# A change to a kernel

A Trainium2 kernel in raw Bass. Each change is traced through the code before it is run; then its result is given, and at the end why.

## The reference

~~~python
import numpy as np
import jax
import jax.numpy as jnp
def _softmax(x, axis=-1):
    return jax.nn.softmax(x, axis=axis)
def _gelu(x):
    return jax.nn.gelu(x, approximate=True)
def _silu(x):
    return jax.nn.silu(x)
def _sigmoid(x):
    return jax.nn.sigmoid(x)
def _layernorm(x, axis=-1, eps=1e-05):
    m = jnp.mean(x, axis=axis, keepdims=True)
    v = jnp.var(x, axis=axis, keepdims=True)
    return (x - m) / jnp.sqrt(v + eps)
def _scatter_add(tgt, idx, src, axis=0):
    return tgt.at[idx].add(src)
def _segment_sum(src, seg, n):
    return jax.ops.segment_sum(src, seg, n)
kernel_name = 'mk_adaln_d1_jaxref_r4_b2df3d'
def setup_inputs(seed: int=0):
    np.random.seed(seed)
    _w = jnp.asarray
    def _L0_attn_setup():
        import jax, jax.numpy as jnp
        import numpy as np
        EMBED = 256
        HEADS = 16
        HEAD_DIM = EMBED // HEADS
        RANK = 8
        ALPHA = 16
        SCALE_LORA = ALPHA / RANK
        def _lora_linear(x, W, b, A, B):
            return x @ W.T + b + SCALE_LORA * (x @ A.T @ B.T)
        key = jax.random.key(seed)
        ks = jax.random.split(key, 17)
        d = {'x': jax.random.normal(ks[0], (2, 512, EMBED), dtype=jnp.float32)}
        names = ['q', 'k', 'v', 'o']
        i = 1
        for n in names:
            d[f'W{n}'] = jax.random.normal(ks[i], (EMBED, EMBED), dtype=jnp.float32) * 0.02
            i += 1
            d[f'b{n}'] = jnp.zeros((EMBED,), dtype=jnp.float32)
            d[f'A{n}'] = jax.random.normal(ks[i], (RANK, EMBED), dtype=jnp.float32) * 0.02
            i += 1
            d[f'B{n}'] = jax.random.normal(ks[i], (EMBED, RANK), dtype=jnp.float32) * 0.02
            i += 1
        return d
    _L0_attn_in = _L0_attn_setup()
    def _L0_ffn_setup():
        import jax, jax.numpy as jnp
        import numpy as np
        B, S, H, F, E = (1, 512, 256, 512, 8)
        def _swiglu(x, wg, wu, wd):
            return jax.nn.silu(x @ wg.T) * (x @ wu.T) @ wd.T
        key = jax.random.key(seed)
        ks = jax.random.split(key, 8)
        sc = 1.0 / np.sqrt(H)
        scf = 1.0 / np.sqrt(F)
        return {'hidden_states': jax.random.normal(ks[0], (B, S, H), jnp.float32), 'gate_w': jax.random.normal(ks[1], (E, H), jnp.float32) * sc, 'shared_gate': jax.random.normal(ks[2], (F, H), jnp.float32) * sc, 'shared_up': jax.random.normal(ks[3], (F, H), jnp.float32) * sc, 'shared_down': jax.random.normal(ks[4], (H, F), jnp.float32) * scf, 'r_gate': jax.random.normal(ks[5], (E, F, H), jnp.float32) * sc, 'r_up': jax.random.normal(ks[6], (E, F, H), jnp.float32) * sc, 'r_down': jax.random.normal(ks[7], (E, H, F), jnp.float32) * scf}
    _L0_ffn_in = _L0_ffn_setup()
    _L0_c = _w((lambda *s: np.random.randn(*s).astype(np.float32) * 0.05)(2, 256))
    _L0_wmod = _w((lambda *s: np.random.randn(*s).astype(np.float32) * 0.05)(256, 6 * 256) * 256 ** (-0.5))
    _d = {'L0_attn_x': _L0_attn_in['x'], 'L0_attn_Wq': _L0_attn_in['Wq'], 'L0_attn_bq': _L0_attn_in['bq'], 'L0_attn_Aq': _L0_attn_in['Aq'], 'L0_attn_Bq': _L0_attn_in['Bq'], 'L0_attn_Wk': _L0_attn_in['Wk'], 'L0_attn_bk': _L0_attn_in['bk'], 'L0_attn_Ak': _L0_attn_in['Ak'], 'L0_attn_Bk': _L0_attn_in['Bk'], 'L0_attn_Wv': _L0_attn_in['Wv'], 'L0_attn_bv': _L0_attn_in['bv'], 'L0_attn_Av': _L0_attn_in['Av'], 'L0_attn_Bv': _L0_attn_in['Bv'], 'L0_attn_Wo': _L0_attn_in['Wo'], 'L0_attn_bo': _L0_attn_in['bo'], 'L0_attn_Ao': _L0_attn_in['Ao'], 'L0_attn_Bo': _L0_attn_in['Bo'], 'L0_ffn_gate_w': _L0_ffn_in['gate_w'], 'L0_ffn_shared_gate': _L0_ffn_in['shared_gate'], 'L0_ffn_shared_up': _L0_ffn_in['shared_up'], 'L0_ffn_shared_down': _L0_ffn_in['shared_down'], 'L0_ffn_r_gate': _L0_ffn_in['r_gate'], 'L0_ffn_r_up': _L0_ffn_in['r_up'], 'L0_ffn_r_down': _L0_ffn_in['r_down'], 'L0_c': _L0_c, 'L0_wmod': _L0_wmod}
    _x0 = _d['L0_attn_x']
    _d['L0_attn_x'] = jax.random.normal(jax.random.fold_in(jax.random.key(seed), 1), (2, 2048, 256), dtype=_x0.dtype)
    del _x0
    return _d
def reference(L0_attn_x, L0_attn_Wq, L0_attn_bq, L0_attn_Aq, L0_attn_Bq, L0_attn_Wk, L0_attn_bk, L0_attn_Ak, L0_attn_Bk, L0_attn_Wv, L0_attn_bv, L0_attn_Av, L0_attn_Bv, L0_attn_Wo, L0_attn_bo, L0_attn_Ao, L0_attn_Bo, L0_ffn_gate_w, L0_ffn_shared_gate, L0_ffn_shared_up, L0_ffn_shared_down, L0_ffn_r_gate, L0_ffn_r_up, L0_ffn_r_down, L0_c, L0_wmod):
    def _L0_attn_ref(x, Wq, bq, Aq, Bq, Wk, bk, Ak, Bk, Wv, bv, Av, Bv, Wo, bo, Ao, Bo):
        import jax, jax.numpy as jnp
        import numpy as np
        EMBED = 256
        HEADS = 16
        HEAD_DIM = EMBED // HEADS
        RANK = 8
        ALPHA = 16
        SCALE_LORA = ALPHA / RANK
        def _lora_linear(x, W, b, A, B):
            return x @ W.T + b + SCALE_LORA * (x @ A.T @ B.T)
        N, S, _ = x.shape
        Q = _lora_linear(x, Wq, bq, Aq, Bq).reshape(N, S, HEADS, HEAD_DIM)
        K = _lora_linear(x, Wk, bk, Ak, Bk).reshape(N, S, HEADS, HEAD_DIM)
        V = _lora_linear(x, Wv, bv, Av, Bv).reshape(N, S, HEADS, HEAD_DIM)
        energy = jnp.einsum('nqhd,nkhd->nhqk', Q, K) / jnp.sqrt(jnp.float32(HEAD_DIM))
        attn = jax.nn.softmax(energy, axis=-1)
        out = jnp.einsum('nhqk,nkhd->nqhd', attn, V).reshape(N, S, EMBED)
        return _lora_linear(out, Wo, bo, Ao, Bo)
    def _L0_ffn_ref(hidden_states, gate_w, shared_gate, shared_up, shared_down, r_gate, r_up, r_down):
        import jax, jax.numpy as jnp
        import numpy as np
        B, S, H, F, E = (1, 512, 256, 512, 8)
        def _swiglu(x, wg, wu, wd):
            return jax.nn.silu(x @ wg.T) * (x @ wu.T) @ wd.T
        b, s, h = hidden_states.shape
        x = hidden_states.reshape(-1, h)
        shared_out = _swiglu(x, shared_gate, shared_up, shared_down)
        logits = x @ gate_w.T
        top_id = jnp.argmax(logits, axis=-1)
        score = jax.nn.sigmoid(jnp.max(logits, axis=-1))
        xs = x * score[:, None]
        def body(acc, ws):
            wg, wu, wd, e = ws
            xe = jnp.where((top_id == e)[:, None], xs, 0.0)
            return (acc + _swiglu(xe, wg, wu, wd), None)
        acc0 = jnp.zeros_like(x)
        routed_out, _ = jax.lax.scan(body, acc0, (r_gate, r_up, r_down, jnp.arange(E)))
        return (shared_out + routed_out).reshape(b, s, h)
    x = L0_attn_x
    mod = (_silu(L0_c) @ L0_wmod).reshape(L0_c.shape[0], 6, 1, -1)
    sa, ca, ga, sb, cb, gb = (mod[:, 0], mod[:, 1], mod[:, 2], mod[:, 3], mod[:, 4], mod[:, 5])
    ga = (2 * (ga >= 0) - 1) * jnp.maximum(jnp.abs(ga), 0.25)
    gb = (2 * (gb >= 0) - 1) * jnp.maximum(jnp.abs(gb), 0.25)
    h = _layernorm(x, axis=-1) * (1 + ca) + sa
    x = x + ga * _L0_attn_ref(h, L0_attn_Wq, L0_attn_bq, L0_attn_Aq, L0_attn_Bq, L0_attn_Wk, L0_attn_bk, L0_attn_Ak, L0_attn_Bk, L0_attn_Wv, L0_attn_bv, L0_attn_Av, L0_attn_Bv, L0_attn_Wo, L0_attn_bo, L0_attn_Ao, L0_attn_Bo)
    h = _layernorm(x, axis=-1) * (1 + cb) + sb
    x = x + gb * _L0_ffn_ref(h, L0_ffn_gate_w, L0_ffn_shared_gate, L0_ffn_shared_up, L0_ffn_shared_down, L0_ffn_r_gate, L0_ffn_r_up, L0_ffn_r_down)
    return x
_drawn_inputs = setup_inputs
def setup_inputs(seed=0):
    import zlib
    import numpy as np
    out = dict(_drawn_inputs(seed))
    spreads = {'L0_attn_bq': (0.0, 0.8),
     'L0_attn_bk': (0.0, 2.0),
     'L0_attn_bv': (0.0, 0.755),
     'L0_attn_bo': (0.0, 0.758)}
    factors = {'L0_attn_Wq': 8.0,
     'L0_attn_Aq': 8.0,
     'L0_attn_Bq': 8.0,
     'L0_attn_Wk': 8.0,
     'L0_attn_Ak': 8.0,
     'L0_attn_Bk': 8.0,
     'L0_attn_Wv': 8.0,
     'L0_attn_Av': 8.0,
     'L0_attn_Bv': 8.0,
     'L0_attn_Wo': 6.094,
     'L0_attn_Ao': 8.0,
     'L0_attn_Bo': 8.0}
    for name, (base, spread) in spreads.items():
        noise = np.random.default_rng([zlib.crc32(name.encode()), seed]).standard_normal(out[name].shape)
        drawn = base * np.exp(spread * noise) if base else spread * noise
        out[name] = jnp.asarray(drawn.astype(out[name].dtype))
    for name, factor in factors.items():
        out[name] = (out[name] * factor).astype(out[name].dtype)
    return out
~~~

## The kernel

This version passes the check below. Parts that the changes do not touch are left out, as marked.

~~~python
from contextlib import ExitStack
import numpy as np
import concourse.bass as bass
from concourse import mybir
F32 = mybir.dt.float32
BF16 = mybir.dt.bfloat16
U32 = mybir.dt.uint32
ALU = mybir.AluOpType
ACT = mybir.ActivationFunctionType
AX = mybir.AxisListType
P = 128
B, S, D = 2, 2048, 256
H, DH = 16, 16
R = 8
LORA_SCALE = 2.0
F, E = 512, 8
T = B * S
HALF = D // P
FC = F // P
CH = 512
NCH = T // CH
CPB = S // CH
TPC = CH // P
NT = T // P
KT = S // P
NH = B * H
NTILE = NT + E - 1
NSLOT = NTILE * P
ZERO = 3
EPS = 1e-5
AHEAD = 2
HROWS = 4 * DH
LROWS = 2 * DH
# ... lines 34 to 47 stand in the diff
def wait(eng, semaphore, n):
    if not isinstance(n, int) or n > 0:
        eng.wait_ge(semaphore, n)
class Region:
    def __init__(self, nc, start, end):
        self.nc, self.at, self.end = nc, start, end
    def __call__(self, name, shape, dt=F32):
        size = int(np.prod(shape[1:])) * (2 if dt == BF16 else 4)
        t = self.nc.alloc_sbuf_tensor_at(name, shape, dt, offset=self.at)
        self.at += -(-size // 32) * 32
        assert self.at <= self.end, name
        return t
class Steps:
    def __init__(self, eng, sem):
        self.eng, self.sem, self.count, self.loop = eng, sem, 0, None
    def __call__(self, ins):
        ins.then_inc(self.sem, 1)
        self.count += 1
        self.eng.wait_ge(self.sem, self.count if self.loop is None else self.loop + self.count)
    def turns(self, index, per):
        self.loop, self.first = index * per, self.count
# ... lines 69 to 74 stand in the diff
    with ExitStack() as ctx:
        def sem(name):
            return ctx.enter_context(nc.semaphore(name))
        ps = ctx.enter_context(nc.psum_tensor("ps", [P, 8, 512], F32))
        def scratch(name, shape, dt=F32):
            return nc.dram_tensor(name, shape, dt, kind="Internal").ap()
        qk_dram = scratch("qk_parts", (2, 3, B * D, S), BF16)
        o_dram = scratch("head_out", (NH, P, CH))
        rl_dram = scratch("inverse_sums", (NH * CPB, CH))
# ... lines 84 to 86 left out
        xs_dram = scratch("sorted_in", (NSLOT, XW))
        top = nc.sbuf_usable_end // 32 * 32
        queries_at = top - NB * 2 * 2 * HS
# ... lines 90 to 92 left out
        ident = held("ident", [P, P])
# ... lines 94 to 96 left out
        rowmod = held("rowmod", [P, B, 4, D])
# ... lines 98 to 102 left out
        zero_row = held("zero_row", [P, XW])
# ... lines 104 to 107 left out
        r = Region(nc, stage_at, experts_at)
        v_all = r("v_all", [P, NT, D])
        order = ((NH - 2) % NB, (NH - 3) % NB, (NH - 1) % NB)
        vs = {n: r(f"vs{n}", [P, KT, 32]) for n in order[:2]}
        k_high, k_low = {}, {}
        for n in order:
            k_high[n], k_low[n] = r(f"k_high{n}", [P, S], BF16), r(f"k_low{n}", [P, S], BF16)
        vs[order[2]] = r(f"vs{order[2]}", [P, KT, 32])
        mb = buffers("mb", [KT, 2, P], BF16, r, NB)
# ... lines 117 to 123 stand in the diff
        q_low = buffers("q_low", [P, HS], BF16, r, NB)
        r = Region(nc, experts_at, queries_at)
        cT = r("cT", [P, HALF, B])
# ... lines 127 to 136 left out
        gtmp_at = r.at
        x_t = buffers("x_t", [P, TPC, D], F32, r)
        xn = buffers("xn", [P, TPC, D], F32, r)
        hT = buffers("hT", [P, HALF, CH], F32, r)
        qf = buffers("qf", [P, CH], F32, r, UQ)
        parts = buffers("parts", [P, 3, CH], BF16, r, UQ)
# ... lines 143 to 148 stand in the diff
        loA = r("loA", [R, 4, D])
        loB = r("loB", [R, 4, D])
        r = Region(nc, experts_at, top)
        rgT = r("rgT", [P, E, HALF, F])
        ruT = r("ruT", [P, E, HALF, F])
        rdT = r("rdT", [P, E, FC, D])
        late_at = experts_at - 4 * (P + NT * E)
        r = Region(nc, late_at, experts_at)
        before = r("before", [P, P])
# ... lines 158 to 236 left out
        s_stack = [sem(f"s_stack{p}") for p in range(NB)]
        s_rows = sem("s_rows")
        s_ones = sem("s_ones")
# ... lines 240 to 245 stand in the diff
        s_exp_free = sem("s_exp_free")
        s_prob_free = sem("s_prob_free")
        s_head = sem("s_head")
        s_hstore = sem("s_hstore")
        s_expert = sem("s_expert")
        s_zero = sem("s_zero")
# ... lines 252 to 301 left out
        def hold(eng):
            eng.sem_inc(s_hold, 1)
# ... lines 304 to 307 left out
        rows = lambda dram, t, n: dram[bass.ds(t * P, n * P), :].rearrange("(t p) d -> p t d", p=P)
# ... lines 309 to 311 left out
        def moments(dve, step, g, u, nth):
            dve.wait_ge(s_x[u], 16 * (nth + 1))
# ... lines 314 to 320 left out
        def normalize(dve, step, g, u):
            dve.wait_ge(s_std, g + 1)
            step(dve.reciprocal(std[:], std[:]))
            wait(dve, s_xn_free, g - 1)
# ... lines 325 to 328 left out
        def setup_sync(sp):
            for dst, src in first_loads[:-1]:
                sp.dma_start(dst[:], src).then_inc(s_const, 16)
            sp.dma_start(wT[:], io["wT"]).then_inc(s_wT, 16)
            sp.dma_start(x_t[1][:], rows(io["x"], TPC, TPC)).then_inc(s_x[1], 16)
            dst, src = first_loads[-1]
            sp.dma_start(dst[:], src).then_inc(s_bv, 16)
            sp.wait_ge(s_norm, 1)
            sp.dma_start(x_t[0][:], rows(io["x"], 2 * TPC, TPC)).then_inc(s_x[0], 16)
            sp.dma_start(wmod[:, :, 512:], io["wmod"][:, :, 512:]).then_inc(s_wrow, 16)
        def setup_scalar(act):
            act.dma_start(x_t[0][:], rows(io["x"], 0, TPC)).then_inc(s_x[0], 16)
            act.dma_start(wmod[:, :, 0:512], io["wmod"][:, :, 0:512]).then_inc(s_wmod, 16)
# ... lines 342 to 360 left out
        def setup_vector(dve, step):
# ... lines 362 to 364 left out
            dve.sem_inc(s_eps, 1)
# ... lines 366 to 372 left out
            for m in range(4):
                dst = wqkv[:, m] if m < 3 else woT[:]
                w = dve.scalar_tensor_tensor(dst.rearrange("p k d -> p (k d)"), ps[:, 4 + m, :], LORA_SCALE,
                                             wT[:, m].rearrange("p k d -> p (k d)"), ALU.mult, ALU.add)
            w.then_inc(s_weff, 1)
            dve.wait_ge(s_mcol, 1)
            step(dve.tensor_copy(colmod[:].rearrange("p v k b -> p (v k b)"), ps[:, 2, 0:2 * HALF * B]))
            dve.tensor_scalar(colmod[:, 1], colmod[:, 1], 1.0, None, ALU.add).then_inc(s_colmod, 1)
            moments(dve, step, 1, 1, 0)
# ... lines 382 to 397 stand in the diff
        def project_sync(sp):
            def load(g, u):
                sp.dma_start(x_t[u][:], rows(io["x"], g * TPC, TPC)).then_inc(s_x[u], 16)
            def store(g, b, j):
                for o in range(UQ):
                    half = o % 2
                    sp.wait_ge(s_qf_free, UQ + UQ * g + o + 1)
                    dst = qk_dram[o // 2].rearrange("s (b c) t -> c s b t", b=B)
                    sp.dma_start(dst[half * P:(half + 1) * P, :, bass.ds(b, 1), bass.ds(j * CH, CH)].squeeze(2),
# ... lines 407 to 415 left out
            for o in range(UQ):
                sp.wait_ge(s_parts[o], 16 * (CPB + 1))
# ... lines 418 to 421 left out
            for dst, src in late_loads:
                sp.dma_start(dst[:], src).then_inc(s_late, 16)
            store(CPB + 1, 1, 1)
            stack(sp, (0, 2))
            for dst, name in ((wgT, "wgT"), (wuT, "wuT"), (wdT, "wdT")):
                sp.dma_start(dst[:], io[name]).then_inc(s_shared, 16)
            for g in range(CPB + 2, NCH):
                store(g, 1, g % CPB)
        BESIDE = {CPB: 2, CPB + 1: 8, CPB + 2: 11, CPB + 3: PAIRS - 21}
        def units_beside(g):
            if g not in BESIDE:
                return iter(()), [0] * 7
            first = sum(n for c, n in BESIDE.items() if c < g)
            n = BESIDE[g]
            share = [0, 0, 0, 0, 0, 0, n] if g == CPB else [n * (i + 1) // 7 - n * i // 7 for i in range(7)]
# ... lines 437 to 443 stand in the diff
                for k in range(HALF):
                    for t in range(TPC):
                        mm = pe.transpose(ps[:, k, t * P:(t + 1) * P], xn[u][:, t, k * P:(k + 1) * P], ident[:])
# ... lines 447 to 461 left out
            def chunk(g, u):
                static = isinstance(g, int)
                units, share = units_beside(g if static else None)
# ... lines 465 to 481 left out
        def project_scalar(act):
            act.sem_inc(s_qbank_free, AHEAD)
            for o in range(UQ):
                act.sem_inc(s_parts[o], 16)
            act.wait_ge(s_colmod, 1)
            def modulate(g, u, b):
                act.wait_ge(s_xn_free, g + 1)
                wait(act, s_v, 1 + 2 * (g - 1))
# ... lines 490 to 493 left out
            def take(g, o):
                bank, scale = 2 + o % 2, 0.25 if o < 2 else 1.0
# ... lines 496 to 501 left out
            def middle(g, o):
                act.wait_ge(s_rest, UQ * g + o + 1)
                act.copy(parts[o][:, 1, :], rest[o][:]).then_inc(s_mid, 1)
# ... lines 505 to 518 left out
            with act.Fori(0, CPB // 2) as i:
                for u in range(2):
                    chunk(2 * i + u, u, (2 * i + u + 1) // CPB, True, True)
            for g in range(CPB, NCH):
                chunk(g, g % 2, 1, g + 1 < NCH, g + 2 < NCH)
# ... lines 524 to 530 stand in the diff
                                  ps[:, 7, :].rearrange("p (c d) -> p c d", d=D),
                                  bv_row[:].unsqueeze(1).to_broadcast([P, 2, D]), ALU.add).then_inc(s_vbank_free, 1)
            def chunk(g, u, nth, more2):
                units, share = units_beside(g if isinstance(g, int) else None)
# ... lines 535 to 541 stand in the diff
                v(g, 0)
                beside(3)
                if more2:
                    normalize(dve, step, g + 2, u)
# ... lines 546 to 548 left out
            with dve.Fori(0, CPB // 2) as i:
# ... lines 550 to 555 left out
        def project_gpsimd(pool, step):
# ... lines 557 to 561 left out
            pool.sem_inc(s_rows, 1)
            pool.sem_inc(s_qf_free, UQ)
            def remainder(g, o):
                pool.wait_ge(s_qbank_free, AHEAD + UQ * g + o + 1)
                pool.tensor_tensor(rest[o][:], qf[o][:], parts[o][:, 0, :], ALU.subtract).then_inc(s_rest, 1)
            def last_part(g, o):
                pool.wait_ge(s_mid, UQ * g + o + 1)
                pool.tensor_tensor(parts[o][:, 2, :], rest[o][:], parts[o][:, 1, :],
                                   ALU.subtract).then_inc(s_qf_free, 1)
# ... lines 571 to 579 left out
        num = lambda h: NB * h[0] + h[1]
        nth = lambda h: h[0] + h[1] // NB
        buf = lambda h: h[1] % NB
        plus = lambda h, k: (h[0], h[1] + k)
        def sum_halves(b):
            n, w = P // 2, CH // 2
            pairs = slice(b * n, (b + 1) * n)
# ... lines 587 to 593 left out
        def store_inverse(sp, b):
            sp.wait_ge(s_rl, b + 1)
            for src, pairs, cols in sum_halves(b):
                sp.dma_start(rl_dram[pairs, cols], src).then_inc(s_rlst, 16)
        def invert(dve, b):
            mine = sums[:, b * CH // 2:(b + 1) * CH // 2]
            dve.wait_ge(s_sums, 32 * (b + 1))
            dve.reciprocal(mine, mine).then_inc(s_rl, 1)
        def stack(sp, h):
            p = buf(h)
            mine = bass.ds(num(h) * DH, DH)
            q_parts, k_parts = qk_dram[0], qk_dram[1]
            for u in range(2):
                first, cols = u * HROWS, slice(u * HS, (u + 1) * HS)
                for part in range(2):
                    at = slice(first + part * 2 * DH, first + (part + 1) * 2 * DH)
                    sp.dma_start(q_high[p][at, :], q_parts[0:2, mine, cols]).then_inc(s_stack[p], 16)
                    sp.dma_start(k_high[p][at, :], k_parts[part:part + 1].to_broadcast([2, B * D, S])[:, mine, :]
                                 ).then_inc(s_stack[p], 16)
                for n, (q_part, k_part) in enumerate(((2, 0), (0, 2))):
                    at = slice(first + n * DH, first + (n + 1) * DH)
                    sp.dma_start(q_low[p][at, :], q_parts[q_part, mine, cols]).then_inc(s_stack[p], 16)
                    sp.dma_start(k_low[p][at, :], k_parts[k_part, mine, :]).then_inc(s_stack[p], 16)
# ... lines 617 to 625 stand in the diff
                        sp.dma_start(q_low[p][row:row + 1, :].rearrange("a (t c) -> a t c", t=HT),
                                     mb[p][u * HT:(u + 1) * HT, m, :]).then_inc(s_mrows[p], 16)
            def head_store(h):
                sp.wait_ge(s_head, num(h) + 1)
                sp.dma_start(o_dram[bass.ds(num(h), 1)].squeeze(0), head_out[:]).then_inc(s_hstore, 16)
            def turn(h, last):
                if last >= 2:
                    sp.wait_ge(s_score, 2 * KT * num(h))
# ... lines 634 to 640 stand in the diff
            maxima((0, 0))
            maxima((0, 1))
            for n in range(1, NH):
                turn((0, n), NH - 1 - n)
            sp.wait_ge(s_rlst, 32)
            sp.wait_ge(s_prob_free, AHEAD + KT * (NH - 1))
            merge_load(sp, 0, 0, 0, 0)
# ... lines 648 to 678 stand in the diff
            pe.wait_ge(s_vbank_free, 1 + 2 * NCH)
            def scores(h, kt, i):
                p = buf(h)
                if kt == 0 and i == 0:
                    pe.wait_ge(s_mrows[p], 64 * (nth(h) + 2))
                pe.wait_ge(s_exp_free, 2 * KT * num(h) + 2 * kt + i + 1)
                for n, (keys, queries) in enumerate(((k_high[p], q_high[p]), (k_low[p], q_low[p]))):
                    for u in range(2):
                        mine = slice(u * HROWS, u * HROWS + (LROWS + 2 if n else HROWS))
# ... lines 688 to 690 left out
            def weigh(h, kt):
                if kt == 0:
                    pe.wait_ge(s_vs, num(h) + 1)
                    pe.wait_ge(s_head, num(h))
                pe.wait_ge(s_exp_free, AHEAD + 2 * KT * num(h) + 2 * kt + 2)
# ... lines 696 to 698 left out
                mm.then_inc(s_prob_free, 1)
            def turn(h, after):
                for kt in range(1, KT + 1 if after else KT):
                    this = (h, kt) if kt < KT else (plus(h, 1), 0)
                    following = (h, kt + 1) if kt + 1 < KT else (plus(h, 1), kt + 1 - KT)
                    first, who = LEAD + 2 * (kt - 1), plus(h, 1)
                    if first >= PAIRS:
                        first, who = first - PAIRS, plus(h, 2)
                    beside = after >= (1 if who == plus(h, 1) else 2)
# ... lines 708 to 715 stand in the diff
                    if after or kt + 1 < KT:
                        scores(*following, 0)
                if not after:
                    weigh(h, KT - 1)
# ... lines 720 to 723 left out
            for n in range(2 * B):
                for k in range(HALF):
                    mm = pe.matmul(ps[:, n, :], cB[:, k, n // 2, :],
                                   wmod[:, k, (n % 2 + 1) * 512:(n % 2 + 2) * 512], start=(k == 0), stop=(k == 1))
                mm.then_inc(s_mrow, 1)
# ... lines 729 to 772 stand in the diff
            act.sem_inc(s_hstore, 16)
            def exps(n, kt):
                act.wait_ge(s_prob_free, KT * n + kt + 1)
                for half in range(2):
                    act.wait_ge(s_score, 2 * KT * n + 2 * kt + half + 1)
                    act.activation(prob[:, kt % 2, :].rearrange("p (u c n) -> p u c n", u=2, c=2)[:, :, half, :],
                                   ps[:, 2 * half:2 * half + 2, :], ACT.Exp).then_inc(s_exp_free, 1)
            def head_copy(n):
# ... lines 781 to 795 stand in the diff
            pool.tensor_copy(zero_row[:, D:XW], tags[:, NT, :]).then_inc(s_ones, 1)
            pool.wait_ge(s_ones, 1)
            pool.wait_ge(s_vbank_free, 1 + 2 * NCH)
            def stage(h):
# ... lines 800 to 828 stand in the diff
            for k in range(HALF):
                heads = o_dram[bass.ds(b * H + k * (H // HALF), H // HALF)]
                rows_of = heads[:, bass.ds(32 * j, 32), :]
                sp.dma_start(o_in[u][:, k, :], rows_of[:, 0:DH, :]).then_inc(s_oin[u], 16)
                inv = rl_dram.rearrange("(n j) t -> n j t", j=CPB)[bass.ds(b * H + k * (H // HALF), H // HALF)]
                sp.dma_start(l_in[u][:, k, :], inv[:, bass.ds(j, 1), :].to_broadcast(
                    [H // HALF, DH, CH])).then_inc(s_oin[u], 16)
        def merge_load_x(sp, g, u):
            sp.dma_start(x_in[u][:], rows(io["x"], g * TPC, TPC)).then_inc(s_xin[u], 16)
        def merge_sync(sp):
            load = lambda *chunk: merge_load(sp, *chunk)
            def following(g, u, b, j):
                sp.wait_ge(s_op, g + 1)
                load(g + 2, u, b, j)
                sp.wait_ge(s_x1, g + 1)
                merge_load_x(sp, g + 2, u)
                store(g, u)
            def store(g, u):
                sp.wait_ge(s_x1, g + 1)
                sp.dma_start(rows(x1_dram, g * TPC, TPC), x1[u][:]).then_inc(s_x1st[u], 16)
            sp.wait_ge(s_head, NH)
# ... lines 850 to 853 left out
            sp.dma_start(before[:], io["before"]).then_inc(s_before, 16)
# ... lines 855 to 865 left out
        GATE_BANK = (4, 0)
        DOWN_BANK = (6, 2)
        RANK_BANK = 6
        def gate_up(pe, g, fc):
            bank = GATE_BANK[fc % 2]
# ... lines 871 to 876 left out
        def route_ranks(pe):
            pe.wait_ge(s_before, 16)
            pe.wait_ge(s_oh, 1)
            for k, counted in enumerate((before, ones)):
                mm = pe.matmul(ps[:, RANK_BANK, k * NT * E:(k + 1) * NT * E], counted[:],
                               onehot[:].rearrange("p t e -> p (t e)"), start=True, stop=True)
            mm.then_inc(s_rank, 1)
        OUT_BANK = (0, 5)
# ... lines 885 to 891 stand in the diff
                for t in range(TPC):
                    for k in range(HALF):
                        mm = pe.matmul(ps[:, OUT_BANK[u] + t // 2, t % 2 * D:(t % 2 + 1) * D],
# ... lines 895 to 925 left out
            pe.sem_inc(s_gu_free, AHEAD)
# ... lines 927 to 936 left out
        def merge_vector(dve, step):
            def divide(g, u, nth):
                dve.wait_ge(s_oin[u], 64 * (nth + 1))
                dve.tensor_tensor(o_in[u][:], o_in[u][:], l_in[u][:], ALU.mult).then_inc(s_on, 1)
            def residual(g, u, nth, b):
                dve.wait_ge(s_op, g + 1)
                dve.wait_ge(s_x1st[u], 16 * (nth + 1))
# ... lines 944 to 947 left out
                dve.tensor_tensor(x1[u][:], x1[u][:], x_in[u][:], ALU.add).then_inc(s_x1, 1)
# ... lines 949 to 956 left out
            def normalize2(g, u, nth):
                dve.wait_ge(s_std2, g + 1)
                step(dve.reciprocal(std2[:], std2[:]))
                wait(dve, s_h2_free, g - 1)
                dve.wait_ge(s_h2st[u], 16 * (nth + 1))
# ... lines 962 to 965 left out
            for u in range(2):
                dve.sem_inc(s_x1st[u], 16)
                dve.sem_inc(s_h2st[u], 16)
# ... lines 969 to 971 left out
            dve.wait_ge(s_hstore, 16 * (NH + 1))
# ... lines 973 to 988 left out
        def merge_gpsimd(pool, step):
            def bias(g, u, nth, b):
                pool.wait_ge(s_xin[u], 16 * (nth + 1))
                hold(pool)
                pool.tensor_tensor(x_in[u][:], x_in[u][:], gbo[:, bass.ds(b, 1), :].to_broadcast([P, TPC, D]),
                                   ALU.add).then_inc(s_xb, 1)
            def modulate(g, u, b):
# ... lines 996 to 1000 left out
                pool.tensor_tensor(h2[u][:], h2[u][:], rowmod[:, bass.ds(b, 1), 1, :].to_broadcast(
                    [P, TPC, D]), ALU.add).then_inc(s_h2, 1)
# ... lines 1003 to 1013 left out
        def merge_scalar(act):
            act.sem_inc(s_h2T, 1)
            act.sem_inc(s_lg, 1)
# ... lines 1017 to 1019 left out
            def take(g, u):
                act.wait_ge(s_h2, g + 1)
                act.dma_start(rows(h2_dram, g * TPC, TPC), h2[u][:]).then_inc(s_h2st[u], 16)
# ... lines 1023 to 1027 left out
            def take_logits(g):
                act.wait_ge(s_lgp, g + 1)
                act.copy(logits[:, bass.ds(TPC * g, TPC), :].rearrange("p t e -> p (t e)"),
                         ps[:, 7, 0:TPC * E]).then_inc(s_lg, 1)
# ... lines 1032 to 1052 left out
        def shared_hidden(dve, g, u, fc):
            dve.wait_ge(s_silu, FC * g + fc + 1)
            if fc == 0:
                wait(dve, s_y, g - 1)
            dve.tensor_tensor(hid[u][:, fc, :], sgate[fc % 2][:], ps[:, GATE_BANK[fc % 2] + 1, :],
                              ALU.mult).then_inc(s_gu_free, 1)
        def route_vector(dve, step):
# ... lines 1060 to 1085 left out
            need, p, q, at = (segs[:, k, :] for k in range(4))
# ... lines 1087 to 1104 left out
            dve.tensor_scalar(tile_e[:], tile_f[:], float(E - 1), None, ALU.min).then_inc(s_route, 1)
# ... lines 1106 to 1108 left out
        def shared_sync(sp):
# ... lines 1110 to 1113 left out
            def load(g, u):
                sp.dma_start(xr[u][:], rows(x1_dram, g * TPC, TPC)).then_inc(s_xr[u], 16)
            def token_rows(i, u):
                wait(sp, s_scat[u], 16 * i)
                sp.dma_start(sc_x[u][:, 0:D], h2_dram[bass.ds((NSC * i + u) * P, P), :]).then_inc(s_scx[u], 16)
# ... lines 1119 to 1122 left out
            def store(g, u):
                sp.wait_ge(s_x2, g + 2)
                sp.dma_start(rows(x2_dram, g * TPC, TPC), xr[u][:]).then_inc(s_x2st[u], 16)
# ... lines 1126 to 1140 left out
        def scatter_gpsimd(pool, step):
            pool.wait_ge(s_route, 1)
            pool.wait_ge(s_sig, 1)
            pool.wait_ge(s_zero, 16 * (NTILE // ZERO + 1))
# ... lines 1145 to 1157 left out
        def shared_tensor(pe):
            def down(g, u):
                pe.wait_ge(s_gu_free, AHEAD + FC * (g + 1))
# ... lines 1161 to 1188 left out
        def shared_vector(dve, step):
# ... lines 1190 to 1192 left out
            def residual(g, u, nth, b):
# ... lines 1194 to 1197 left out
                dve.wait_ge(s_xr[u], 16 * (nth + 1))
                dve.tensor_tensor(xr[u][:], xr[u][:], ymod[:], ALU.add).then_inc(s_x2, 1)
                dve.wait_ge(s_x2, g + 2)
            dve.sem_inc(s_x2, 1)
# ... lines 1202 to 1216 left out
        def turns(eng, turn, lead, step=None):
# ... lines 1218 to 1232 left out
        def routed_load(sp, k):
            u = tbuf(k)
            wait(sp, s_xs_free, tnum(k) - NX + 1)
            wait(sp, s_sel, tnum(k) - NX + 1)
            sp.dma_start(xs[u][:], xs_dram[bass.ds(tnum(k) * P, P), :]).then_inc(s_xs[u], 16)
# ... lines 1238 to 1245 left out
        def routed_tensor(pe):
            pe.wait_ge(s_expert, 48 * E)
            def turn_in(k):
                pe.wait_ge(s_xsc, tnum(k) + 1)
                wait(pe, s_xsT, tnum(k))
# ... lines 1251 to 1261 left out
            def turn_hidden(k):
                u = pair(k)
                pe.wait_ge(s_ehid, tnum(k) + 1)
                wait(pe, s_ehT, tnum(k))
# ... lines 1266 to 1313 left out
        def routed_vector(dve, step, last_residual):
# ... lines 1315 to 1335 left out
            def index(k):
                u = tbuf(k)
                wait(dve, s_ost[u], 16 * tnth(k))
                dve.tensor_copy(cix[u][:], xs[u][:, D + 1:D + 2]).then_inc(s_ix, 1)
# ... lines 1340 to 1434 left out
def laid_out(a):
# ... lines 1436 to 1440 left out
    at = lambda n: a["L0_attn_" + n]
# ... lines 1442 to 1466 left out
def kernel(**inputs):
# ... lines 1468 to 1470 left out
    arrays, io = {}, {}
    for name, a in laid_out({k: np.asarray(v) for k, v in inputs.items()}).items():
        a = np.ascontiguousarray(a)
        arrays["in_" + name] = a
        io[name] = nc.dram_tensor("in_" + name, a.shape, mybir.dt.from_np(a.dtype), kind="ExternalInput").ap()
# ... lines 1476 to 1479 left out
~~~

## The check

Each version is built for the chip and then run in the instruction-level simulator with its race detector on. The run must end, and the outputs must be finite and agree with the reference within bounds. A version can fail by a data race, a semaphore race, a deadlock, NaN or inf, wrong values, a read of memory that it has not written, or a refusal by the build. The simulator fills memory that was never written with NaN and refuses most reads of bytes that still belong to an earlier tile.

## Change 1, to the kernel above

~~~diff
--- before.py
+++ after.py
@@ -34,14 +34,17 @@
 HT = KT // 2
 HS = S // 2
 PAIRS = HT * CPB
-LEAD = 10
+LEAD = 12
 UNITS = 2 * PAIRS
 STACK = 16 * 16
 UQ = 2 * D // P
 TAGS = 4
 XW = D + TAGS
-MAXIMA = UNITS + 1
 RING = 3
+TURN_AT = 2
+FOLDS = 3
+FOLDED = 64
+COPIED = (3, 7, 13, 17, 23, 27)
 NSC = 4
 NX = 4
 NB = 3
@@ -69,6 +72,32 @@
     def close(self, trips, per):
         assert self.count == self.first + per, (self.count, self.first, per)
         self.count, self.loop = self.first + trips * per, None
+class Ring:
+    def __init__(self):
+        self.place, self.released = {}, []
+        count = {"dve": 0, "act": 0}
+        for n in range(NH + 1):
+            for m in range(PAIRS if n < NH else 0):
+                for u in range(2):
+                    self.add((n, m, u), "act" if copied(n, m) and u else "dve", count)
+                if n and m == TURN_AT:
+                    self.add((n - 1, "turned"), "dve", count)
+        self.add((NH - 1, "turned"), "dve", count)
+        self.total = count
+    def add(self, what, engine, count):
+        self.place[what] = len(self.released)
+        count[engine] += 1
+        self.released.append((engine, count[engine]))
+    def bank(self, what):
+        return 4 + self.place[what] % RING
+    def made(self, what):
+        return self.place[what] + 1
+    def taken(self, what):
+        return self.released[self.place[what]][1]
+def copied(n, m):
+    return n > 0 and m in COPIED
+def fold_number(n, m):
+    return (n - 1) * len(COPIED) + COPIED.index(m)
 def buffers(name, shape, dt, region, n=2):
     return [region(f"{name}{i}", shape, dt) for i in range(n)]
 def block_kernel(nc, io, out):
@@ -117,7 +146,7 @@
         head_out = r("head_out_sb", [P, CH])
         prob_at = r.at
         prob = r("prob", [P, 2, S])
-        mx = r("mx", [P, KT, CPB])
+        mx = buffers("mx", [P, KT, CPB], F32, r)
         mneg = r("mneg", [P, KT])
         r = Region(nc, queries_at, top)
         q_high = buffers("q_high", [P, HS], BF16, r, NB)
@@ -143,6 +172,9 @@
         stats = r("stats", [P, TPC, 6])
         mv = r("mv", [P, TPC, 2])
         std = r("std", [P, TPC])
+        r = Region(nc, r.at, queries_at)
+        taken = buffers("taken", [P, CH], F32, r, FOLDS)
+        folded = buffers("folded", [P, len(COPIED) // 2, 2, FOLDED], F32, r)
         gtmp = Region(nc, gtmp_at, queries_at)("gtmp", [P, 2, B, 2, D])
         r = Region(nc, prob_at, experts_at)
         rest = buffers("rest", [P, CH], F32, r, UQ)
@@ -240,6 +272,9 @@
         s_vs = sem("s_vs")
         s_max = sem("s_max")
         s_ring = sem("s_ring")
+        s_copied = sem("s_copied")
+        s_fold = sem("s_fold")
+        s_unfold = sem("s_unfold")
         s_neg = sem("s_neg")
         s_mrows = [sem(f"s_mrows{p}") for p in range(NB)]
         s_score = sem("s_score")
@@ -382,16 +417,17 @@
             normalize(dve, step, 1, 1)
             dve.wait_ge(s_csilu, 1)
             dve.tensor_copy(cB[:], cS[:].unsqueeze(3).to_broadcast([P, HALF, B, P])).then_inc(s_crow, 1)
-        def gates(pool, step):
+        def scale_modulation(pool, step):
             pool.wait_ge(s_mod, 4)
             step(pool.tensor_scalar(rowmod[:, :, 2, :], rowmod[:, :, 2, :], 1.0, None, ALU.add))
-            for v in (0, 3):
-                g, mag, sign = rowmod[:, :, v, :], gtmp[:, 0, :, v // 3, :], gtmp[:, 1, :, v // 3, :]
-                step(pool.tensor_scalar(sign, g, 0.0, 2.0, ALU.is_ge, ALU.mult))
-                step(pool.tensor_scalar(sign, sign, -1.0, None, ALU.add))
-                step(pool.tensor_tensor(mag, sign, g, ALU.mult))
-                step(pool.tensor_scalar(mag, mag, 0.25, None, ALU.max))
-                step(pool.tensor_tensor(g, sign, mag, ALU.mult))
+        def gate(pool, step, v):
+            g, mag, sign = rowmod[:, :, v, :], gtmp[:, 0, :, v // 3, :], gtmp[:, 1, :, v // 3, :]
+            step(pool.tensor_scalar(sign, g, 0.0, 2.0, ALU.is_ge, ALU.mult))
+            step(pool.tensor_scalar(sign, sign, -1.0, None, ALU.add))
+            step(pool.tensor_tensor(mag, sign, g, ALU.mult))
+            step(pool.tensor_scalar(mag, mag, 0.25, None, ALU.max))
+            step(pool.tensor_tensor(g, sign, mag, ALU.mult))
+        def gate_bias(pool):
             pool.tensor_tensor(gbo[:], rowmod[:, :, 0, :], bo_row[:].unsqueeze(1).to_broadcast([P, B, D]),
                                ALU.mult).then_inc(s_gates, 1)
             pool.wait_ge(s_gates, 1)
@@ -437,7 +473,6 @@
             return iter(range(first, first + n)), share
         def project_tensor(pe):
             pe.sem_inc(s_v, 1)
-            pe.sem_inc(s_max, 1)
             def turn(g, u):
                 pe.wait_ge(s_norm, g + 1)
                 wait(pe, s_hT, g)
@@ -524,7 +559,6 @@
         def project_vector(dve, step):
             dve.sem_inc(s_vbank_free, 1)
             dve.wait_ge(s_bv, 16)
-            dve.sem_inc(s_ring, 1)
             def v(g, half):
                 dve.wait_ge(s_v, 2 * g + half + 2)
                 dve.tensor_tensor(v_all[:, bass.ds(TPC * g + 2 * half, 2), :],
@@ -535,7 +569,7 @@
                 def beside(*steps):
                     for s in steps:
                         for _ in range(share[s]):
-                            reduce_pair(dve, step, (0, 0), next(units))
+                            reduce_pair(dve, (0, 0), next(units))
                 if more2:
                     moments(dve, step, g + 2, u, nth + 1)
                 beside(0, 1, 2)
@@ -617,9 +651,9 @@
         def attend_sync(sp):
             for o in range(UQ):
                 sp.wait_ge(s_parts[o], 16 * (NCH + 1))
-            def maxima(h, last=False):
+            def maxima(h):
                 p = buf(h)
-                sp.wait_ge(s_ring, MAXIMA * (num(h) + 1) + (1 if last else 2))
+                sp.wait_ge(s_ring, ring.taken((num(h), "turned")))
                 for u in range(2):
                     for m in range(2):
                         row = u * HROWS + LROWS + m
@@ -634,7 +668,7 @@
                     stack(sp, plus(h, 2))
                 head_store(plus(h, -1))
                 if last >= 1:
-                    maxima(plus(h, 1), last == 1)
+                    maxima(plus(h, 1))
                 if last == 1:
                     fetch_sums(sp, 0)
                     store_inverse(sp, 0)
@@ -648,31 +682,26 @@
             merge_load_x(sp, 0, 0)
             merge_load(sp, 1, 1, 0, 1)
             head_store((0, NH - 1))
-        item = lambda k: k + (k > 0)
-        first_head = lambda h: isinstance(h[0], int) and num(h) == 0
-        ring_bank = lambda k: 4 + item(k) % RING
-        TURNED_BANK = 4 + 1
+        ring = Ring()
+        def ring_place(pe, what):
+            at = ring.place[what]
+            if at >= RING:
+                engine, n = ring.released[at - RING]
+                pe.wait_ge(s_ring if engine == "dve" else s_copied, n)
+            return ps[:, ring.bank(what), :]
         def max_pair(pe, h, m):
-            p, t, c = buf(h), m // CPB, m % CPB
-            def unit(u):
+            p, n, t, c = buf(h), num(h), m // CPB, m % CPB
+            if m == 0:
+                pe.wait_ge(s_stack[p], STACK * (nth(h) + 1))
+            banks = [ring_place(pe, (n, m, u)) for u in range(2)]
+            for u in range(2):
                 mine = slice(u * HROWS, (u + 1) * HROWS)
-                pe.matmul(ps[:, ring_bank(2 * m + u), :], q_high[p][mine, t * P:(t + 1) * P],
+                pe.matmul(banks[u], q_high[p][mine, t * P:(t + 1) * P],
                           k_high[p][mine, c * CH:(c + 1) * CH], start=True, stop=True).then_inc(s_max, 1)
-            if m:
-                pe.wait_ge(s_ring, MAXIMA * num(h) + item(2 * m + 1) - RING + 1)
-                unit(0)
-                unit(1)
-                return
-            pe.wait_ge(s_stack[p], STACK * (nth(h) + 1))
-            if not first_head(h):
-                pe.wait_ge(s_ring, MAXIMA * num(h) - 1)
-            unit(0)
-            if not first_head(h):
-                turn_maxima(pe, plus(h, -1))
-            unit(1)
         def turn_maxima(pe, h):
+            bank = ring_place(pe, (num(h), "turned"))
             pe.wait_ge(s_neg, num(h) + 1)
-            pe.transpose(ps[0:KT, TURNED_BANK, 0:P], mneg[:, :], ident[:]).then_inc(s_max, 1)
+            pe.transpose(bank[0:KT, 0:P], mneg[:, :], ident[:]).then_inc(s_max, 1)
         def attend_tensor(pe):
             pe.sem_inc(s_prob_free, AHEAD)
             pe.wait_ge(s_qbank_free, AHEAD + UQ * NCH)
@@ -708,8 +737,8 @@
                     scores(*this, 1)
                     if beside:
                         max_pair(pe, who, first)
-                    elif first == 0 and after == 1:
-                        turn_maxima(pe, plus(h, 1))
+                    if first == TURN_AT and num(who) <= NH:
+                        turn_maxima(pe, plus(who, -1))
                     weigh(h, kt - 1)
                     if beside:
                         max_pair(pe, who, first + 1)
@@ -729,44 +758,51 @@
                 for m in range(n * LEAD // 4, (n + 1) * LEAD // 4):
                     if m:
                         max_pair(pe, (0, 1), m)
+                    if m == TURN_AT:
+                        turn_maxima(pe, (0, 0))
             pe.wait_ge(s_mod, 4)
             scores((0, 0), 0, 0)
             scores((0, 0), 0, 1)
             scores((0, 0), 1, 0)
             for n in range(NH):
                 turn((0, n), min(NH - 1 - n, 2))
-        def reduce_pair(dve, step, h, m):
-            t, c = m // CPB, m % CPB
-            for u in range(2):
-                k = 2 * m + u
-                if k == 1 and not first_head(h):
-                    turned_maxima(dve, step, plus(h, -1))
-                dve.wait_ge(s_max, 2 if first_head(h) and k == 0 else MAXIMA * num(h) + item(k) + 1)
+        def reduce_pair(dve, h, m):
+            n, t, c = num(h), m // CPB, m % CPB
+            for u in range(1 if copied(n, m) else 2):
+                what = (n, m, u)
                 at = u * HT + t
-                dve.tensor_reduce(mx[:, at, c:c + 1], ps[:, ring_bank(k), :], AX.X, ALU.max).then_inc(s_ring, 1)
-        def turned_maxima(dve, step, h, last=False):
-            dve.wait_ge(s_max, MAXIMA * (num(h) + 1) + (1 if last else 2))
+                dve.wait_ge(s_max, ring.made(what))
+                dve.tensor_reduce(mx[n % 2][:, at, c:c + 1], ps[:, ring.bank(what), :], AX.X,
+                                  ALU.max).then_inc(s_ring, 1)
+        def turned_maxima(dve, step, h):
+            what = (num(h), "turned")
+            dve.wait_ge(s_max, ring.made(what))
             dve.wait_ge(s_mrows[buf(h)], 64 * (nth(h) + 1))
-            turned = ps[0:KT, TURNED_BANK, 0:P]
+            turned = ps[0:KT, ring.bank(what), 0:P]
             step(dve.tensor_copy(mb[buf(h)][:, 0, :], turned))
             dve.tensor_tensor(mb[buf(h)][:, 1, :], turned, mb[buf(h)][:, 0, :],
                               ALU.subtract).then_inc(s_ring, 1)
         def attend_vector(dve, step):
-            def head(h, pairs=range(1, PAIRS), last=False):
-                for m in pairs:
-                    reduce_pair(dve, step, h, m)
-                dve.wait_ge(s_ring, MAXIMA * (num(h) + 1))
-                dve.tensor_reduce(mneg[:], mx[:], AX.X, ALU.max, negate=True).then_inc(s_neg, 1)
-                if last:
-                    turned_maxima(dve, step, h, last)
-                else:
-                    dve.wait_ge(s_neg, num(h) + 1)
-                    reduce_pair(dve, step, plus(h, 1), 0)
+            def negate(n):
+                if n:
+                    dve.wait_ge(s_fold, n * len(COPIED))
+                    rows = mx[n % 2][:].rearrange("p t c -> p (t c)")[:, UNITS // 2:UNITS // 2 + 30]
+                    dve.tensor_reduce(rows.rearrange("p (i k) -> p i k", k=10)[:, :, 3:8:4], folded[n % 2][:], AX.X,
+                                      ALU.max).then_inc(s_unfold, 1)
+                    dve.wait_ge(s_unfold, n)
+                dve.wait_ge(s_ring, ring.taken((n, PAIRS - 1, 0 if copied(n, PAIRS - 1) else 1)))
+                dve.tensor_reduce(mneg[:], mx[n % 2][:], AX.X, ALU.max, negate=True).then_inc(s_neg, 1)
             for p in range(NB):
                 dve.sem_inc(s_mrows[p], 64)
-            head((0, 0), pairs=())
             for n in range(1, NH):
-                head((0, n), last=n == NH - 1)
+                for m in range(PAIRS):
+                    reduce_pair(dve, (0, n), m)
+                    if m == 0:
+                        negate(n - 1)
+                    if m == TURN_AT:
+                        turned_maxima(dve, step, (0, n - 1))
+            negate(NH - 1)
+            turned_maxima(dve, step, (0, NH - 1))
             invert(dve, 0)
         def attend_scalar(act):
             act.sem_inc(s_exp_free, AHEAD)
@@ -781,15 +817,28 @@
                 act.wait_ge(s_prob_free, AHEAD + KT * (n + 1))
                 act.wait_ge(s_hstore, 16 * (n + 1))
                 act.copy(head_out[:], ps[:, 7, :]).then_inc(s_head, 1)
+            def take_maxima(n, m):
+                if n >= NH or not copied(n, m):
+                    return
+                k = fold_number(n, m)
+                wait(act, s_fold, k - FOLDS + 1)
+                act.wait_ge(s_max, ring.made((n, m, 1)))
+                act.copy(taken[k % FOLDS][:], ps[:, ring.bank((n, m, 1)), :]).then_inc(s_copied, 1)
             for c in range(4):
                 act.wait_ge(s_mrow, c + 1)
                 act.copy(rowmod[:].rearrange("p b v d -> p (b v d)")[:, c * 512:(c + 1) * 512],
                          ps[:, c, :]).then_inc(s_mod, 1)
+                for m in range(c * LEAD // 4, (c + 1) * LEAD // 4):
+                    take_maxima(1, m)
             for n in range(NH):
                 for kt in range(KT):
                     exps(n, kt)
                     if n and kt == 0:
                         head_copy(n - 1)
+                    before_now = PAIRS * (n + 1) + LEAD + 2 * (kt - 1)
+                    if n or kt:
+                        for ahead in range(2):
+                            take_maxima((before_now + ahead) // PAIRS, (before_now + ahead) % PAIRS)
             head_copy(NH - 1)
         def attend_gpsimd(pool, step):
             pool.wait_ge(s_late, 16 * len(late_loads))
@@ -800,29 +849,56 @@
                 n = num(h)
                 pool.tensor_copy(vs[buf(h)][:, :, 0:DH],
                                  v_all[:, bass.ds(n // H * KT, KT), bass.ds(n % H * DH, DH)]).then_inc(s_vs, 1)
+            padded = xs_dram.rearrange("(n p) d -> p n d", p=P)
+            def zero(piece):
+                pool.dma_start(padded[:, bass.ds(piece * ZERO, ZERO), :],
+                               zero_row[:].unsqueeze(1).to_broadcast([P, ZERO, XW])).then_inc(s_zero, 16)
+            def fold(n, m):
+                k = fold_number(n, m)
+                rows, j = taken[k % FOLDS], COPIED.index(m)
+                pool.wait_ge(s_copied, k + 1)
+                w = CH // 2
+                while w >= FOLDED:
+                    a, b = rows[:, 0:w], rows[:, w:2 * w]
+                    step(pool.tensor_tensor(a, a, b, ALU.subtract))
+                    step(pool.tensor_scalar(a, a, 3.0e38, 0.0, ALU.min, ALU.max))
+                    if w > FOLDED:
+                        step(pool.tensor_tensor(a, a, b, ALU.add))
+                    w //= 2
+                wait(pool, s_unfold, n - 2)
+                pool.tensor_tensor(folded[n % 2][:, j // 2, j % 2, :], a, b, ALU.add).then_inc(s_fold, 1)
+            def following(n):
+                pool.wait_ge(s_prob_free, AHEAD + KT * (n - 1))
+                stage((0, n + 1))
+                i, u = divmod(n + 1 - NB, NB)
+                if i < E and u < 2:
+                    dst, name = ((rgT, "rgT"), (ruT, "ruT"))[u]
+                    pool.dma_start(dst[:, bass.ds(i, 1)], io[name][:, bass.ds(i, 1)]).then_inc(s_expert, 16)
+                elif i < E:
+                    zero(i)
+                else:
+                    zero(n + 1 - NB * (E + 1) + E)
             for n in range(NB):
                 stage((0, n))
             for o in range(UQ):
                 pool.wait_ge(s_parts[o], 16 * (NCH + 1))
-            gates(pool, step)
-            padded = xs_dram.rearrange("(n p) d -> p n d", p=P)
-            def zero(piece):
-                pool.dma_start(padded[:, bass.ds(piece * ZERO, ZERO), :],
-                               zero_row[:].unsqueeze(1).to_broadcast([P, ZERO, XW])).then_inc(s_zero, 16)
             pool.dma_start(x2_dram[T:T + P, :], zero_row[:, 0:D]).then_inc(s_zero, 16)
-            with pool.Fori(0, E) as i:
-                for u in range(NB):
-                    pool.wait_ge(s_prob_free, AHEAD + KT * (NB * i + u + 1))
-                    stage((i, NB + u))
-                    if u < 2:
-                        dst, name = ((rgT, "rgT"), (ruT, "ruT"))[u]
-                        pool.dma_start(dst[:, bass.ds(i, 1)], io[name][:, bass.ds(i, 1)]).then_inc(s_expert, 16)
-                zero(i)
-            for n in range(NB * (E + 1), NH):
-                pool.wait_ge(s_prob_free, AHEAD + KT * (n - NB + 1))
-                stage((0, n))
-                zero(n - NB * (E + 1) + E)
+            scale_modulation(pool, step)
+            for m in COPIED:
+                fold(1, m)
+                if m == COPIED[1]:
+                    gate(pool, step, 0)
+                if m == COPIED[5]:
+                    gate(pool, step, 3)
+            for n in range(2, NH):
+                for m in COPIED:
+                    fold(n, m)
+                    if n == 2 and m == COPIED[0]:
+                        gate_bias(pool)
+                    if m == COPIED[1] and n + 1 < NH:
+                        following(n)
             pool.wait_ge(s_exp_free, AHEAD + 2 * KT * NH)
+            pool.wait_ge(s_fold, (NH - 1) * len(COPIED))
             for e in range(E):
                 pool.dma_start(rdT[:, e:e + 1], io["rdT"][:, e:e + 1]).then_inc(s_expert, 16)
         def merge_load(sp, g, u, b, j):
@@ -885,7 +961,8 @@
         def merge_tensor(pe):
             pe.wait_ge(s_late, 16 * len(late_loads))
             pe.wait_ge(s_exp_free, AHEAD + 2 * KT * NH)
-            pe.wait_ge(s_ring, MAXIMA * NH + 1)
+            pe.wait_ge(s_ring, ring.total["dve"])
+            pe.wait_ge(s_copied, ring.total["act"])
             def out_proj(g, u):
                 pe.wait_ge(s_on, g + 1)
                 wait(pe, s_x1, g - 1)
~~~

### Trace

1. Hunks in order.
 - Constants: `LEAD` 10→12, `MAXIMA` removed, `TURN_AT`, `FOLDS`, `FOLDED`, `COPIED` added.
 - `Ring`, `copied`, `fold_number`: a table of ring places, releasing engine and count.
 - `mx` becomes two buffers. `taken` (3 × 2048 B) and `folded` (2 × 1536 B) are new, after `std`.
 - Semaphores `s_copied`, `s_fold`, `s_unfold` are new. The priming increments of `s_max` and `s_ring` go.
 - `gates` is split in three. `maxima` waits `ring.taken`.
 - `max_pair`, `turn_maxima`, `reduce_pair`, `turned_maxima` use banks 4 to 6 through `Ring`.
 - Scalar gains `take_maxima`. Pool gains `fold` and `following`, unrolled. `merge_tensor` waits both totals.

2. Places. PAIRS = 32. Head 0 fills places 0..63, all released by Vector. Head 1: m=0 at 64,65; m=1 at 66,67; m=2 at 68,69; turned(0) at 70; m=3 at 71 (Vector) and 72 (Scalar). Does PE issue in this order? At the start of attention, `range(n * LEAD // 4, (n + 1) * LEAD // 4)` gives 0-2, 3-5, 6-8, 9-11, with turned(0) after m=2; pair (1,0) must come from left-out lines, as `if m:` implies. In `turn`, kt=1 gives pairs 12,13 and kt=10 gives 30,31. Then kt=11 gives 0,1 of head h+2, and kt=12 gives 2, turned(h+1), 3. The orders agree.

3. The last trip. For h=30, pairs of head 31 end at kt=10. At kt=12 `num(who)` is 32 <= NH, so turned(31) is issued, the last place. For h=31, `num(who)` is 33 and nothing is issued. Vector ends with `negate(NH - 1)` and turned(31). Both agree with `Ring`.

4. Counts. `made` is place+1, and every place has one PE increment of `s_max`; the removed priming increment matches that. `turned_maxima` raises `s_ring` once (its first copy goes to `step`), as `add` counts it. `s_copied` becomes fold_number+1, which equals the "act" count. Each of these semaphores has one incrementing engine.

5. Bank collisions. A write at place p waits for release p-3. Place 72 waits for 69; place 75 waits for Scalar's release of 72. Vector on (n,m,0) and Scalar on (n,m,1) read adjacent places, hence different banks. The Trainium skill's PSUM page says two engines on one bank and quadrant collide, reads included; the three-bank rotation keeps them apart.

6. Scalar's take order. At n=0, kt=1, `before_now` is 44, so (1,12),(1,13); PE issues these in turn(0) kt=1. At n, kt=0 it is 32(n+1)+10, so (n+1,10),(n+1,11), which are turn(n-1) kt=16. At kt=11 it is (n+2,0). Head 1's m=3 and m=7 fall in the `c` loop. Targets with n>=NH return. All six are taken, in order.

7. Can PE and Scalar lock? All `COPIED` are odd, the second pair of a step. Pair m+2, the second of the next step, needs the take of m; Scalar takes m after `exps(n, kt)`. That take needs only pair m, which follows `weigh(h, kt - 1)`, whose exponentials are already done. No cycle there.

8. Scalar against Pool. Copy k waits `s_fold` >= k-2, so fold k-3 is done before `taken[k % 3]` is reused; fold k waits `s_copied` >= k+1. Pool also stops in `following(n)` for `AHEAD + KT * (n - 1)`, all weights through head n-2. It stands after fold (n,7). Copy (n,23) needs fold (n,7); copy (n,27) needs fold (n,13). Both copies occur in turn(n-1), after weigh(n-2,15) was issued in turn(n-2). No cycle.

9. Vector against Pool. `negate(n)` waits `s_fold` >= 6n, and PE waits the resulting `s_neg` in turn(n-1) kt=12. Fold (n,27) depends on the copy near kt=8 of that turn, and on step 8's wait, already met. `fold(n)` waits `s_unfold` >= n-2, given in turn(n-3). Closed.

10. Sync. `maxima((0,1))` needs turned(1), in turn(0) kt=12, after pairs (2,0..2). Those need `stack(sp, (0, 2))`, issued in projection. Later `turn(h)` issues `stack(plus(h, 2))` before `maxima(plus(h, 1))`, so turned(h+1) finds its stack. `scores` of the next head's first half come at kt=15, after kt=12. Closed.

11. `mx` indices. Pair m, u=1 lies at flat (8+t)*4+c = 32+m. The slice [32:62] viewed as 3×10 with 3:8:4 gives m = 3,7,13,17,23,27, exactly `COPIED`. Source [P,3,2,64] reduces to [P,3,2]; j//2, j%2 orders them alike. Every entry is written before `negate` reads it, with the waits on `s_unfold` and `s_ring` that the Vector page's same-engine read-after-write warning requires.

12. Reuse of `mx` and `mneg`. `negate(n)` reads `mx[n%2]` in head n+1; its next writer is head n+2. Between them `turned_maxima(n)` waits on a transpose that waited on `s_neg` n+1. That transpose also protects `mneg`. Closed.

13. The fold's values. Widths 256, 128, 64: relu(a-b)+b is the maximum up to rounding; at 64 the final add goes to `folded`. The variables a, b left from w=64 are the right ones. Every dependent Pool operation is under `step`, as the GPSIMD page's warning about cores asks. The result is a softmax shift used identically in numerator and sum, so rounding cancels.

14. Aliases of `taken` and `folded`. `rdT` starts 65536 B after `experts_at`. The printed tiles from `gtmp_at` through `parts` make 45056 B. If `wmod` (12288), `wT` (8192) and `wqkv` (6144) stand in the left-out lines, the new tiles begin above 71680 and touch only `rdT`. Its loads wait `s_exp_free` for every head, which follows from the last `negate`, and `s_fold`. The space to `queries_at` is 86016 B; with about 31 KB in front the sum comes near 85.3 KB. The exact total cannot be formed, since declarations are left out; this margin is the main residual doubt. `mx` adds 256 B in another region.

15. Is `gtmp` overwritten too early? It overlies early expert slices. Both gates run in head 1's folds under `step`; `gate_bias` runs before `following(2)`, the first expert load. Closed.

16. `following` coverage. Staged heads are 3..31. n=2 loads `rgT` 0, n=3 `ruT` 0, n=4 `zero(0)`; N=27..31 zero pieces 8..12, of 13. `s_expert` totals 48*E. The wait equals the old one, KT*(N-2). Closed.

17. Weighing. The riskiest access is Scalar's copy into `taken`, closed by `wait(act, s_fold, k - FOLDS + 1)`; bank reuse is closed by `ring_place`. No printed line yields a fault. A build refusal over SBUF space is the likeliest miss, ahead of an alias in left-out declarations. The forecast is a pass.

Verdict before the run: it passes the check (chance of passing: 80 in 100).

### Result

The version passed the check. It also gave the right result on a Trainium2 chip.

## Why change 1 passed

A near version produced NaN or inf:

~~~text
NonfiniteError: dt.float32@ps_set:[[4096, 128], [1, 1024]]_acted has 54 nonfinite elements, 0.04119873046875%
~~~

From that version to this one:

~~~diff
--- before.py
+++ after.py
@@ -738,5 +738,5 @@
                     if beside:
                         max_pair(pe, who, first)
-                    if first == TURN_AT and num(who) > 1 and num(who) <= NH:
+                    if first == TURN_AT and num(who) <= NH:
                         turn_maxima(pe, plus(who, -1))
                     weigh(h, kt - 1)
@@ -759,4 +759,6 @@
                     if m:
                         max_pair(pe, (0, 1), m)
+                    if m == TURN_AT:
+                        turn_maxima(pe, (0, 0))
             pe.wait_ge(s_mod, 4)
             scores((0, 0), 0, 0)
~~~

The rule comes from the code. `Ring` fixes a place, bank and count for every item, so PE must issue exactly that list.

The change could break most easily at head 0's transpose. `Ring` puts turned(0) at place 70, bank 5, after pair (1,2). Inside `turn`, `first == TURN_AT` occurs first with `who` = head 2 and issues turned(1), so turned(0) needs its own line: `if m == TURN_AT:` with `turn_maxima(pe, (0, 0))`.

The near version lacks it. The `num(who) > 1` it carries is inert, since `num(who)` is at least 2 there.

Without the transpose, place 71's matmul raises `s_max` to 71, which meets Vector's `made` of 71. Vector then reads bank 5, where pair (1,1)'s second unit, place 67, still lies. Raw scores are copied into `mb` as head 0's negated maxima.

The message fits: 1024 elements per partition of PSUM is the two-bank input of `exps`, and 54 of 131072 is the printed percentage. Likely `ACT.Exp` overflowed on scores shifted by wrong maxima. The message names no head.

In the passing version each place has one PE increment, and `ring_place` waits for the release three places earlier.

The trace in hindsight. Step 2 decided it: it put turned(0) after pair (1,2) in PE's order and matched it with place 70; step 4 tied each place to one `s_max` increment.

Step 7 is false at "That take needs only pair m": the take first executes `wait(act, s_fold, k - FOLDS + 1)`. Step 8 supplies that dependency, so the conclusion stands.

Step 13 overstates the warning about cores that it cites. That warning concerns partitions that a different core wrote, while every operand of `fold` covers all partitions from 0, so each core reads back its own. The `step` waits are in the code either way, so the conclusion stands.

Step 2 rested on left-out lines for pair (1,0). Step 14 rested on left-out declarations for 86016 B and the near-85.3 KB sum. The result settles that the build finds room and that no alias in the left-out declarations spoils this run.

To carry over. When a change replaces counted waits by a precomputed place table, list the issuing engine's items in order and match them with the table, above all the first head's item that the steady loop never issues.
